# A change to a kernel

A Trainium2 kernel in Tile for eight cores. Each change is traced through the code before it is run; then its result is given, and at the end why.

## The inputs

From the reference program:

~~~python
kernel_name = 'mk_prb_d1_jaxref_r8_c7115a'
_drawn_inputs = setup_float32
def setup_float32(seed: int=0):
    np.random.seed(seed)
    _w = jnp.asarray
    def _L0_attn_setup():
        import jax, jax.numpy as jnp
        import numpy as np
        D_MODEL = 128
        NUM_HEADS = 16
        D_K = D_MODEL // NUM_HEADS
        ROPE_THETA = 10000.0
        def _apply_rope(t):
            S, dk = (t.shape[-2], t.shape[-1])
            inv_freq = 1.0 / ROPE_THETA ** (jnp.arange(0, dk, 2) / dk)
            angles = jnp.outer(jnp.arange(S), inv_freq)
            cos = jnp.repeat(jnp.cos(angles), 2, axis=-1).astype(t.dtype)
            sin = jnp.repeat(jnp.sin(angles), 2, axis=-1).astype(t.dtype)
            t_even = t[..., 0::2]
            t_odd = t[..., 1::2]
            t_rot = jnp.stack([-t_odd, t_even], axis=-1).reshape(t.shape)
            return t * cos + t_rot * sin
        key = jax.random.key(0)
        kx, kq, kk, kv, ko = jax.random.split(key, 5)
        B, S = (4, 256)
        std = (2.0 / (D_MODEL + D_MODEL)) ** 0.5
        def w(k):
            return jax.random.truncated_normal(k, -3.0, 3.0, (D_MODEL, D_MODEL), jnp.float32) * std
        return {'x': jax.random.normal(kx, (B, S, D_MODEL), jnp.float32), 'Wq': w(kq), 'Wk': w(kk), 'Wv': w(kv), 'Wo': w(ko)}
    _L0_attn_in = _L0_attn_setup()
    def _L0_ffn_setup():
        import jax, jax.numpy as jnp
        import numpy as np
        B, T, C, E, K, CAP, H = (8, 256, 128, 8, 2, 512, 512)
        key = jax.random.key(0)
        ks = jax.random.split(key, 6)
        s = 0.02
        return {'x': jax.random.normal(ks[0], (B, T, C), jnp.float32), 'rw1': s * jax.random.normal(ks[1], (C, H), jnp.float32), 'rb1': jnp.zeros((H,), jnp.float32), 'rw2': s * jax.random.normal(ks[2], (H, E), jnp.float32), 'rb2': jnp.zeros((E,), jnp.float32), 'ew1': s * jax.random.normal(ks[3], (E, C, H), jnp.float32), 'eb1': jnp.zeros((E, H), jnp.float32), 'ew2': s * jax.random.normal(ks[4], (E, H, C), jnp.float32), 'eb2': jnp.zeros((E, C), jnp.float32)}
    _L0_ffn_in = _L0_ffn_setup()
    _d = {'L0_attn_x': _L0_attn_in['x'], 'L0_attn_Wq': _L0_attn_in['Wq'], 'L0_attn_Wk': _L0_attn_in['Wk'], 'L0_attn_Wv': _L0_attn_in['Wv'], 'L0_attn_Wo': _L0_attn_in['Wo'], 'L0_ffn_rw1': _L0_ffn_in['rw1'], 'L0_ffn_rb1': _L0_ffn_in['rb1'], 'L0_ffn_rw2': _L0_ffn_in['rw2'], 'L0_ffn_rb2': _L0_ffn_in['rb2'], 'L0_ffn_ew1': _L0_ffn_in['ew1'], 'L0_ffn_eb1': _L0_ffn_in['eb1'], 'L0_ffn_ew2': _L0_ffn_in['ew2'], 'L0_ffn_eb2': _L0_ffn_in['eb2']}
    _x0 = _d['L0_attn_x']
    _d['L0_attn_x'] = jax.random.normal(jax.random.fold_in(jax.random.key(0), 1), (8, 512, 128), dtype=_x0.dtype)
    del _x0
    return _d
def setup_float32(seed=0):
    import zlib
    import numpy as np
    out = dict(_drawn_inputs(seed))
    spreads = {'L0_ffn_rb1': (0.0, 0.1),
     'L0_ffn_rb2': (0.0, 0.1),
     'L0_ffn_eb1': (0.0, 0.719),
     'L0_ffn_eb2': (0.0, 0.1)}
    factors = {}
    for name, (base, spread) in spreads.items():
        noise = np.random.default_rng([zlib.crc32(name.encode()), seed]).standard_normal(out[name].shape)
        drawn = base * np.exp(spread * noise) if base else spread * noise
        out[name] = jnp.asarray(drawn.astype(out[name].dtype))
    for name, factor in factors.items():
        out[name] = (out[name] * factor).astype(out[name].dtype)
    return out
def setup_inputs():
    return {k: jnp.asarray(v).astype(jnp.bfloat16) for k, v in setup_float32(0).items()}
~~~

## The kernel

This version passes the check below.

~~~python
from contextlib import ExitStack
import ml_dtypes
import numpy as np
import concourse.bass as bass
from concourse import mybir
from concourse.libnrt import PhysicalAddress, get_dma_mask_from_physical, logical_to_physical_core_id
F32 = mybir.dt.float32
BF = mybir.dt.bfloat16
AF = mybir.ActivationFunctionType
ALU = mybir.AluOpType
AX = mybir.AxisListType
GROUPS = [list(range(8))]
SCALE = 8 ** -0.5
NORM_LIMIT = 169.0
_A = [(m, 32 * m, 256) for m in range(8)]
_B = [(m, max(256, 32 * m), 512) for m in range(16)]
FILLS = [
    [_A[0], _A[1]],
    [_A[2], _A[3], _A[4]],
    [_A[5], _A[6], _A[7], _B[0]],
    [_B[1], _B[2]],
    [_B[3], _B[4]],
    [_B[5], _B[6]],
    [_B[7], _B[8]],
    [_B[9], _B[10], _B[15]],
    [_B[11], _B[12], _B[13], _B[14]],
]
ORDER = (
    "cV cV cA r2 r3 s g0 cV cA v v r4 cV s cV l cV l l l cA cV s l cV l l cV l cA v s cV l n02 cV l l cA l n03 s "
    "cV cA l l l l cA v s v v v cV s v g1 l l cA l l cA+ cA+ cV cA v v g2 cA+ l cA n12 l cA cV+ l n13 cA+ l cA "
    "cA b1 b2 l l z0 y0 l l y1 w0 z1 w1 "
).split()
def input_shard_spec():
    return {"L0_attn_x": (("core_a", "core_b", "hbm"), None, None)}
def _bf16_consts():
    p = np.arange(128)
    ident = np.eye(128)
    tri = (p[:, None] < p[None, :]).astype(np.float64)
    ones = np.ones((128, 128))
    caus = (np.arange(32)[None, :] >= (p % 32)[:, None]).astype(np.float64)
    bones = (p[:, None] // 32 == np.arange(32)[None, :] // 8).astype(np.float64)
    head = np.concatenate([ident, tri, ones, caus, bones, tri + ident], axis=1)
    inv_freq = 1.0 / 10000.0 ** (np.arange(0, 8, 2) / 8)
    ang = np.outer(np.arange(512), inv_freq)
    cos = np.repeat(np.cos(ang), 2, axis=-1).T
    sin = np.repeat(np.sin(ang), 2, axis=-1).T
    trig = np.concatenate([np.tile(cos, (16, 1)), np.tile(sin, (16, 1))], axis=1)
    big = 1e30
    negm = np.where(p[None, :] <= p[:, None], 0.0, -big)
    negc = np.where(np.arange(32)[None, :] >= (p % 32)[:, None], 0.0, -big)
    negsel = -((p % 32)[:, None] == (p // 32)[None, :]).astype(np.float64)
    blk = (p[:, None] // 8 == np.arange(16)[None, :]).astype(np.float64)
    safe = np.concatenate([negm, negc, negsel, blk], axis=1)
    return [a.astype(ml_dtypes.bfloat16) for a in (head, trig, safe)]
def _f32_consts():
    p = np.arange(128)
    hm = ((p % 32) // 8)[:, None] == np.arange(4)[None, :]
    hsel = p[:, None] == 8 * np.arange(16)[None, :]
    return np.concatenate([hm, np.full((128, 1), 1e-5), hsel], axis=1).astype(np.float32)
def kernel(tc, ins, outs):
    nc = tc.nc
    out = outs[0]
    pid = nc.sync.partition_id()
    headc, trigc, safec = _bf16_consts()
    d_safe = nc.inline_tensor(safec, name="c_safe")
    d_head = nc.inline_tensor(headc, name="c_head")
    d_trig = nc.inline_tensor(trigc, name="c_trig")
    d_f32 = nc.inline_tensor(_f32_consts(), name="c_f32")
    sel = (np.arange(8)[None, :] < np.arange(8)[:, None]).astype(np.float32)
    d_sel = nc.inline_tensor(sel, name="c_sel")
    with (
        tc.sbuf_pool(name="cst", bufs=1) as cp,
        tc.sbuf_pool(name="hgp", bufs=4) as hp,
        tc.sbuf_pool(name="pp", bufs=9) as pp,
        tc.psum_pool(name="psH", bufs=2) as psH,
        tc.psum_pool(name="psO", bufs=1) as psO,
        tc.psum_pool(name="psY", bufs=1) as psY,
        ExitStack() as late,
        tc.manual_schedule(),
    ):
        def sb(shape, dt, name):
            return cp.tile(shape, dt, name=name)
        attn_psum = ExitStack()
        psR = attn_psum.enter_context(tc.psum_pool(name="psR", bufs=4))
        V, A, G, T, SY = nc.vector, nc.scalar, nc.gpsimd, nc.tensor, nc.sync
        wa = sb([128, 1], F32, "wa")
        V.memset(wa[:], 0.0)
        A.activation(out=wa[:], in_=wa[:], func=AF.Sqrt)
        x_sb = sb([128, 4, 128], BF, "x_sb")
        SY.dma_start(out=x_sb[:], in_=ins["L0_attn_x"][:, :, :].rearrange("o (p t) c -> p (o t) c", t=4))
        cf = sb([128, 21], F32, "cf")
        A.dma_start(out=cf[:], in_=d_f32[:, :])
        chead = sb([128, 576], BF, "chead")
        A.dma_start(out=chead[:], in_=d_head[:, :])
        wq = sb([128, 4, 128], BF, "wq")
        wk = sb([128, 4, 128], BF, "wk")
        SY.dma_start(out=wq[:, 0, :], in_=ins["L0_attn_Wq"][:, :])
        SY.dma_start(out=wk[:, 0, :], in_=ins["L0_attn_Wk"][:, :])
        b9 = sb([9, 512], BF, "b9")
        SY.dma_start(out=b9[0:8, :], in_=ins["L0_ffn_eb1"][:, :])
        SY.dma_start(out=b9[8:9, :], in_=ins["L0_ffn_rb1"][:].rearrange("(o h) -> o h", o=1))
        rw1 = sb([128, 512], BF, "rw1")
        SY.dma_start(out=rw1[:], in_=ins["L0_ffn_rw1"][:, :])
        trig = sb([128, 2, 512], BF, "trig")
        A.dma_start(out=trig[:].rearrange("p a b -> p (a b)"), in_=d_trig[:, :])
        wv = sb([128, 128], BF, "wv")
        A.dma_start(out=wv[:], in_=ins["L0_attn_Wv"][:, :])
        rw2 = sb([128, 4, 8], BF, "rw2")
        SY.dma_start(out=rw2[:], in_=ins["L0_ffn_rw2"][:, :].rearrange("(p c) e -> p c e", c=4))
        w1 = sb([128, 8, 512], BF, "w1")
        w2 = sb([128, 8, 4, 128], BF, "w2")
        ew1, ew2 = ins["L0_ffn_ew1"], ins["L0_ffn_ew2"]
        def ld1(a, b):
            SY.dma_start(out=w1[:, a:b, :], in_=ew1[a:b, :, :].rearrange("e c h -> c e h"))
        def ld2(a, b):
            SY.dma_start(out=w2[:, a:b, :, :], in_=ew2[a:b, :, :].rearrange("e (p k) c -> p e k c", k=4))
        ld1(0, 2)
        rb2 = sb([128, 8], BF, "rb2")
        SY.dma_start(out=rb2[:], in_=ins["L0_ffn_rb2"][:].partition_broadcast(128))
        selt = sb([8, 1], F32, "selt")
        SY.dma_start(out=selt[:], in_=d_sel[bass.ds(pid, 1), :].rearrange("o r -> r o"))
        ld2(0, 2)
        ld1(2, 5)
        ld2(2, 5)
        ld1(5, 8)
        ld2(5, 8)
        wo = sb([128, 128], BF, "wo")
        SY.dma_start(out=wo[:], in_=ins["L0_attn_Wo"][:, :])
        eb2 = sb([8, 128], BF, "eb2")
        SY.dma_start(out=eb2[:], in_=ins["L0_ffn_eb2"][:, :])
        csafe = sb([128, 304], BF, "csafe")
        SY.dma_start(out=csafe[:], in_=d_safe[:, :])
        negm, negc, negsel, blk = csafe[:, 0:128], csafe[:, 128:160], csafe[:, 160:288], csafe[:, 288:304]
        ident, tri, ones = chead[:, 0:128], chead[:, 128:256], chead[:, 256:384]
        caus, bones, trieq = chead[:, 384:416], chead[:, 416:448], chead[:, 448:576]
        hmask = [cf[:, h : h + 1] for h in range(4)]
        eps = cf[:, 4:5]
        hsel = cf[:, 5:21]
        yps = psY.tile([128, 4, 128], F32, name="yps")
        ypsf = yps[:].rearrange("p t c -> p (t c)")
        od = psO.tile([128, 2, 256], F32, name="od")
        odf = od[:].rearrange("p a q -> p (a q)")
        wu = sb([128, 512], BF, "wu")
        V.memset(wu[:], 0.0)
        for i in range(9):
            T.matmul(ypsf, lhsT=wu[:, 0:128], rhs=wu[:], start=True, stop=True)
        vbd = sb([128, 16, 4, 32], BF, "vbd")
        V.memset(vbd[:], 0.0)
        for w in (wk, wq):
            G.tensor_scalar(out=w[:, 1, 0::2], in0=w[:, 0, 1::2], scalar1=-1.0, scalar2=None, op0=ALU.mult)
            G.tensor_copy(out=w[:, 1, 1::2], in_=w[:, 0, 0::2])
        self_ = sb([8, 128], F32, "self_")
        call = sb([8, 8], F32, "call")
        flags = sb([1, 8], F32, "flags")
        every = sb([128, 2, 8, 256], BF, "every")
        G.memset(every[:], 0.0)
        open_cc = ExitStack()
        cc = open_cc.enter_context(tc.collective(replica_groups=GROUPS, shared_outs=[call[:]], sems=1))
        st = sb([128, 4, 6], F32, "st")
        mv = sb([128, 4, 2], F32, "mv")
        sd = sb([128, 4], F32, "sd")
        rs = sb([128, 4], F32, "rs")
        xn = sb([128, 4, 128], BF, "xn")
        for t in range(4):
            V.bn_stats(out=st[:, t, :], in_=x_sb[:, t, :])
        for t in range(4):
            V.bn_aggr(out=mv[:, t, :], in_=st[:, t, :])
        A.activation(out=sd[:], in_=mv[:, :, 1], func=AF.Sqrt, bias=eps, scale=1.0)
        A.activation(out=wa[:], in_=wa[:], func=AF.Exp)
        V.reciprocal(out=rs[:], in_=sd[:])
        for t in range(4):
            V.tensor_scalar(out=xn[:, t, :], in0=x_sb[:, t, :], scalar1=mv[:, t, 0:1], scalar2=rs[:, t : t + 1],
                            op0=ALU.subtract, op1=ALU.mult)
        bT = sb([128, 4, 9], F32, "bT")
        for k in range(4):
            T.matmul(odf[:, 9 * k : 9 * k + 9], lhsT=b9[:, k::4], rhs=ident[0:9, 0:9], start=True, stop=True)
        A.copy(out=bT[:].rearrange("p k e -> p (k e)"), in_=odf[:, 0:36])
        xnat = sb([128, 128, 4], BF, "xnat")
        xnatf = xnat[:].rearrange("c p t -> c (p t)")
        for i in range(2):
            xT_ps = psH.tile([128, 2, 128], BF, name="xT_ps", tag="h")
            for t in range(2):
                T.transpose(xT_ps[:, t, :], xn[:, 2 * i + t, :], ident)
            dst = xnat[:, :, 2 * i : 2 * i + 2].rearrange("c p t -> c t p")
            if i == 0:
                A.copy(out=dst, in_=xT_ps[:])
            else:
                V.tensor_copy(out=dst, in_=xT_ps[:])
        rw1v = rw1[:].rearrange("c (p k) -> c p k", k=4)
        rh = sb([128, 4, 512], BF, "rh")
        T.matmul(odf, lhsT=wk[:, 0, :], rhs=xnatf, start=True, stop=True)
        T.matmul(ypsf, lhsT=wk[:, 1, :], rhs=xnatf, start=True, stop=True)
        rr = [psR.tile([128, 512], F32, name="r_ps", tag="r") for _ in range(4)]
        qa = psH.tile([128, 512], F32, name="qa", tag="h")
        qb = psH.tile([128, 512], F32, name="qb", tag="h")
        T.matmul(rr[0][:], lhsT=rw1v[:, :, 0], rhs=xnatf, start=True, stop=True)
        T.matmul(qa[:], lhsT=wq[:, 0, :], rhs=xnatf, start=True, stop=True)
        T.matmul(qb[:], lhsT=wq[:, 1, :], rhs=xnatf, start=True, stop=True)
        for k in range(1, 4):
            T.matmul(rr[k][:], lhsT=rw1v[:, :, k], rhs=xnatf, start=True, stop=True)
        for k in range(4):
            A.activation(out=rh[:, k, :], in_=rr[k][:], func=AF.Relu, bias=bT[:, k, 8:9], scale=1.0)
        for i in range(5):
            T.matmul(rr[0][:], lhsT=wu[:, 0:128], rhs=wu[:], start=True, stop=True)
        attn_psum.close()
        psS = attn_psum.enter_context(tc.psum_pool(name="psS", bufs=1, reuse_waits="tile"))
        qT = sb([128, 512], BF, "qT")
        kT = sb([128, 512], BF, "kT")
        kbd = sb([128, 16, 4, 32], BF, "kbd")
        kTv = kT[:].rearrange("p (m k) -> p m k", k=32)
        def rope(half):
            c = slice(256 * half, 256 * half + 256)
            ts = []
            for a, b in ((odf, ypsf), (qa[:], qb[:])):
                t1 = hp.tile([128, 256], BF, name="t1", tag="rope1")
                t2 = hp.tile([128, 256], BF, name="t2", tag="rope2")
                V.tensor_tensor(out=t1[:], in0=a[:, c], in1=trig[:, 0, c], op=ALU.mult)
                V.tensor_tensor(out=t2[:], in0=b[:, c], in1=trig[:, 1, c], op=ALU.mult)
                ts.append((t1, t2))
            V.tensor_tensor(out=kT[:, c], in0=ts[0][0][:], in1=ts[0][1][:], op=ALU.add)
            V.tensor_tensor(out=qT[:, c], in0=ts[1][0][:], in1=ts[1][1][:], op=ALU.add)
        def block_diag(half):
            ms = slice(8 * half, 8 * half + 8)
            for h in range(4):
                eng = G if half else V
                eng.tensor_scalar(out=kbd[:, ms, h, :], in0=kTv[:, ms, :], scalar1=hmask[h], scalar2=None, op0=ALU.mult)
        v_ps = odf.rearrange("p (m x) -> p m x", m=16)
        wvv = wv[:].rearrange("c (g x d) -> c x g d", g=4, x=4)
        v_sb = sb([128, 16, 4, 8], BF, "v_sb")
        def values():
            for m in range(16):
                for h in range(4):
                    T.matmul(v_ps[32 * h : 32 * h + 32, m, :], lhsT=xnatf[:, 32 * m : 32 * m + 32], rhs=wvv[:, h, :, :],
                             start=True, stop=True)
            A.copy(out=v_sb[:].rearrange("p m g d -> p m (g d)"), in_=v_ps)
        def values_bd(eng, h):
            ps = slice(32 * h, 32 * h + 32)
            eng.tensor_copy(out=vbd[ps, :, :, 8 * h : 8 * h + 8], in_=v_sb[ps, :, :, :])
        def warm(n):
            h_ps = psH.tile([128, 512], F32, name="h_ps", tag="h")
            for _ in range(n):
                T.matmul(h_ps[:], lhsT=wu[:, 0:128], rhs=wu[:], start=True, stop=True)
        G.tensor_copy(out=self_[:], in_=selt[:].to_broadcast([8, 128]))
        rope(0)
        block_diag(0)
        w1v = w1[:].rearrange("c e (p k) -> c e p k", k=4)
        hts = {}
        psT = psL = None
        def chunk(e, k, eng, slot):
            if k == 0:
                hts[e] = hp.tile([128, 4, 512], BF, name="ht", tag="ht")
            pool, tag = (psT, "h2") if slot >= 2 else (psH, "h")
            h_ps = pool.tile([128, 512], F32, name="h_ps", tag=tag)
            T.matmul(h_ps[:], lhsT=w1v[:, e, :, k], rhs=xnatf, start=True, stop=True)
            o = hts[e][:, k, :]
            if eng == "A":
                A.activation(out=o, in_=h_ps[:], func=AF.Relu, bias=bT[:, k, e : e + 1], scale=1.0)
            else:
                V.tensor_scalar(out=o, in0=h_ps[:], scalar1=bT[:, k, e : e + 1], scalar2=0.0, op0=ALU.add, op1=ALU.max)
        acc = sb([128, 4, 128], BF, "acc")
        gk = sb([128, 4, 8], F32, "gk")
        def layer2(e, t):
            for k in range(4):
                T.matmul(yps[:, t, :], lhsT=hts[e][:, k, t::4], rhs=w2[:, e, k, :], start=(k == 0), stop=(k == 3))
        def combine(e):
            gb = gk[:, :, e : e + 1].to_broadcast([128, 4, 128])
            if e == 0:
                V.tensor_tensor(out=acc[:], in0=yps[:], in1=gb, op=ALU.mult)
            else:
                tmp = hp.tile([128, 4, 128], BF, name="tmp", tag="tmp")
                V.tensor_tensor(out=tmp[:], in0=yps[:], in1=gb, op=ALU.mult)
                eng = V if e == 5 else G
                eng.tensor_tensor(out=acc[:], in0=acc[:], in1=tmp[:], op=ALU.add)
        L = sb([128, 4, 8], F32, "L")
        top = sb([128, 4, 8], F32, "top")
        M = sb([128, 4, 8], BF, "M")
        cnt = sb([1, 8], F32, "cnt")
        gl = sb([128, 4, 8], F32, "gl")
        gT = sb([8, 4, 128], BF, "gT")
        dl = sb([128, 4, 8], F32, "dl")
        ex = sb([128, 4, 8], F32, "ex")
        def route0():
            lg_ps = yps[:, 0, 0:32].rearrange("p (t e) -> p t e", t=4)
            for t in range(4):
                for k in range(4):
                    T.matmul(lg_ps[:, t, :], lhsT=rh[:, k, t::4], rhs=rw2[:, k, :], start=(k == 0), stop=(k == 3))
            V.tensor_tensor(out=L[:], in0=lg_ps, in1=rb2[:].unsqueeze(1).to_broadcast([128, 4, 8]), op=ALU.add)
            for t in range(4):
                V.max(out=top[:, t, :], in_=L[:, t, :])
            V.tensor_tensor(out=M[:], in0=L[:], in1=top[:, :, 1:2].to_broadcast([128, 4, 8]), op=ALU.is_ge)
            V.tensor_tensor(out=dl[:], in0=L[:], in1=top[:, :, 0:1].to_broadcast([128, 4, 8]), op=ALU.subtract)
        def route1():
            cnt_ps = yps[0:1, 1, 0:8]
            for t in range(4):
                T.matmul(cnt_ps, lhsT=ones[:, 0:1], rhs=M[:, t, :], start=(t == 0), stop=(t == 3))
            V.tensor_copy(out=cnt[:], in_=cnt_ps)
            nonlocal cc
            (recv,) = cc.sems
            inc = cc.remote_dma_broadcast_einops(call[:], cnt[:], remote_sem=recv, repeat="R p f -> S (R p) f")
            cc.wait_inc(recv, inc, acquire=[call[:]])
            open_cc.close()
            A.activation(out=ex[:], in_=dl[:], func=AF.Exp)
        def route2():
            em = sb([128, 4, 8], F32, "em")
            V.tensor_tensor(out=em[:], in0=ex[:], in1=M[:], op=ALU.mult)
            sm = sb([128, 4], F32, "sm")
            V.tensor_reduce(out=sm[:], in_=em[:], axis=AX.X, op=ALU.add)
            rc = sb([128, 4], F32, "rc")
            V.reciprocal(out=rc[:], in_=sm[:])
            V.tensor_tensor(out=gl[:], in0=em[:], in1=rc[:].unsqueeze(2).to_broadcast([128, 4, 8]), op=ALU.mult)
        def route3():
            pos_ps = yps[:, 2, 0:32].rearrange("p (t e) -> p t e", t=4)
            T.matmul(pos_ps, lhsT=self_[:], rhs=call[:].unsqueeze(1).to_broadcast([8, 4, 8]), start=True, stop=False)
            for u in range(4):
                T.matmul(pos_ps[:, 0 : u + 1, :], lhsT=tri, rhs=M[:, u : u + 1, :].to_broadcast([128, u + 1, 8]),
                         start=False, stop=(u == 3))
                if u < 3:
                    T.matmul(pos_ps[:, u + 1 :, :], lhsT=trieq, rhs=M[:, u : u + 1, :].to_broadcast([128, 3 - u, 8]),
                             start=False, stop=False)
            V.scalar_tensor_tensor(out=gk[:], in0=pos_ps, scalar=512.0, in1=gl[:], op0=ALU.is_lt, op1=ALU.mult)
        def route4():
            gkb = sb([128, 4, 8], BF, "gkb")
            V.tensor_copy(out=gkb[:], in_=gk[:])
            for t in range(4):
                T.matmul(yps[0:8, t, :], lhsT=gkb[:, t, :], rhs=ident, start=True, stop=True)
            A.copy(out=gT[:], in_=yps[0:8, :, :])
        sq = sb([128, 2, 512], BF, "sq")
        flag = sb([1, 1], mybir.dt.int32, "flag")
        def guard0():
            nonlocal cc
            cc = open_cc.enter_context(tc.collective(replica_groups=GROUPS, shared_outs=[flags[:]], sems=1))
            G.tensor_tensor(out=sq[:, 0, :], in0=qT[:], in1=qT[:], op=ALU.mult)
            G.tensor_tensor(out=sq[:, 1, :], in0=kT[:], in1=kT[:], op=ALU.mult)
        def guard1():
            n_ps = psH.tile([128, 8, 16], F32, name="n_ps", tag="h")
            for j in range(8):
                T.matmul(n_ps[:, j, :], lhsT=sq[:, j // 4, 128 * (j % 4) : 128 * (j % 4) + 128], rhs=blk, start=True, stop=True)
            nm = sb([128, 1], F32, "nm")
            V.tensor_reduce(out=nm[:], in_=n_ps[:].rearrange("p j h -> p (j h)"), axis=AX.X, op=ALU.max)
            nb = sb([128, 1], BF, "nb")
            V.tensor_scalar(out=nb[:], in0=nm[:], scalar1=NORM_LIMIT, scalar2=None, op0=ALU.is_gt)
            return nb
        def guard2(nb):
            f_ps = psH.tile([1, 1], F32, name="f_ps", tag="h")
            T.matmul(f_ps[:], lhsT=nb[:], rhs=ones[:, 0:1], start=True, stop=True)
            fm = sb([1, 1], F32, "fm")
            V.tensor_copy(out=fm[:], in_=f_ps[:])
            nonlocal cc
            (recv,) = cc.sems
            inc = cc.remote_dma_broadcast_einops(flags[:], fm[:], remote_sem=recv, repeat="R p f -> S p (R f)")
            cc.wait_inc(recv, inc, acquire=[flags[:]])
            open_cc.close()
            cc = None
        def guard3():
            V.tensor_reduce(out=flag[:], in_=flags[:], axis=AX.X, op=ALU.max)
        Ps = {}
        def scores(i, mxT=None):
            S = psS.tile([128, 4, 512], F32, name="S", tag="S")
            off = 0
            for m, q0, q1 in FILLS[i]:
                n = q1 - q0
                for g in range(4):
                    gs = slice(32 * g, 32 * g + 32)
                    T.matmul(S[:, g, off : off + n], lhsT=kbd[gs, m, :, :].rearrange("p h k -> p (h k)"),
                             rhs=qT[gs, q0:q1], start=True, stop=mxT is None)
                    if mxT is not None:
                        if q0 == 32 * m:
                            T.matmul(S[:, g, off : off + 32], lhsT=ident, rhs=negc, start=False, stop=False)
                        T.matmul(S[:, g, off : off + n], lhsT=negsel[gs, :], rhs=mxT[gs, q0:q1], start=False, stop=True)
                off += n
            P = pp.tile([128, 4, 512], BF, name="P", tag="P")
            Ps[i] = P
            A.activation(out=P[:, :, 0:off], in_=S[:, :, 0:off], func=AF.Exp, scale=SCALE)
            off = 0
            for m, q0, q1 in FILLS[i]:
                if q0 == 32 * m and mxT is None:
                    d = P[:, :, off : off + 32]
                    G.tensor_tensor(out=d, in0=d, in1=caus.unsqueeze(1).to_broadcast([128, 4, 32]), op=ALU.mult)
                off += q1 - q0
        def av(i, half):
            off = 0
            if FILLS[i][0][0] == 0 and half == 0 or i == 2 and half == 1:
                T.matmul(odf, lhsT=wu[:, 0:128], rhs=wu[:], start=True, stop=False)
            for m, q0, q1 in FILLS[i]:
                n = q1 - q0
                if q1 == 256 * (half + 1):
                    last = m == 7 if half == 0 else m == 14
                    c0 = q0 - 256 * half
                    for j in range(2):
                        for g in range(4):
                            lhsT = vbd[:, m, g, :] if j == 0 else bones
                            T.matmul(od[32 * g : 32 * g + 32, j, c0 : c0 + n], lhsT=lhsT, rhs=Ps[i][:, g, off : off + n],
                                     start=False, stop=last and j == 1)
                off += n
        aT = sb([128, 512], BF, "aT")
        rex = [sb([128, 2, 16, 8], BF, f"rex{half}") for half in range(2)]
        def norm1():
            ds = hp.tile([128, 256], F32, name="ds", tag="ds")
            A.copy(out=ds[:], in_=od[:, 1, :])
            return ds
        def norm2(half, ds):
            for u in range(2):
                T.matmul(od[:, 1, 16 * u : 16 * u + 16], lhsT=ds[:, 128 * u : 128 * u + 128], rhs=hsel, start=True, stop=True)
            rd = hp.tile([128, 32], F32, name="rd", tag="rd")
            V.reciprocal(out=rd[:], in_=od[:, 1, 0:32])
            V.tensor_copy(out=rex[half][:].rearrange("p u h d -> p (u h) d"), in_=rd[:].unsqueeze(2).to_broadcast([128, 32, 8]))
        def norm3(half):
            for u in range(2):
                T.matmul(od[:, 1, 128 * u : 128 * u + 128], lhsT=rex[half][:, u, :, :].rearrange("p h d -> p (h d)"), rhs=ident,
                         start=True, stop=True)
            rb = hp.tile([128, 256], BF, name="rb", tag="rb")
            A.copy(out=rb[:], in_=od[:, 1, :])
            V.tensor_tensor(out=aT[:, 256 * half : 256 * half + 256], in0=od[:, 0, :], in1=rb[:], op=ALU.mult)
        bs = sb([128, 4, 128], F32, "bs")
        mine = sb([128, 4, 128], BF, "mine")
        def base_early(base):
            T.matmul(base[:].rearrange("p t c -> p (t c)"), lhsT=ident, rhs=x_sb[:].rearrange("p t c -> p (t c)"), start=True, stop=False)
            for t in range(4):
                T.matmul(base[:, t, :], lhsT=gT[:, t, :], rhs=eb2[:], start=False, stop=False)
        def base_late(base):
            for t in range(4):
                T.matmul(base[:, t, :], lhsT=aT[:, t::4], rhs=wo[:], start=False, stop=(t == 3))
            V.tensor_tensor(out=bs[:], in0=base[:], in1=acc[:], op=ALU.add)
        def layer2_last(yl, a):
            for t in (2 * a, 2 * a + 1):
                for k in range(4):
                    T.matmul(yl[:, t, :], lhsT=hts[7][:, k, t::4], rhs=w2[:, 7, k, :], start=(k == 0), stop=(k == 3))
        def add_expert(y, e, a, dst):
            for t in (2 * a, 2 * a + 1):
                V.scalar_tensor_tensor(out=dst[:, t, :], in0=y[:, t, :], scalar=gk[:, t, e : e + 1], in1=bs[:, t, :],
                                       op0=ALU.mult, op1=ALU.add)
        def send(cc, a):
            recv = cc.sems[a]
            inc = cc.remote_dma_broadcast_einops(every[:, a, :, :], mine[:, 2 * a : 2 * a + 2, :].rearrange("p t c -> p (t c)"),
                                                 remote_sem=recv, repeat="R p f -> S p R f")
            cc.wait_inc(recv, inc, acquire=[every[:, a, :, :]])
        def send_to_first(cc):
            for arm in tc.SwitchCoreId([mybir.EngineType.Pool], n=128):
                rank = arm.logical % 8
                phys = [logical_to_physical_core_id(arm.logical - rank + r, 0, trn_type="TRN2") for r in range(8)]
                to = PhysicalAddress.from_phys(phys[0])
                masks = [get_dma_mask_from_physical(p, phys[0]) for p in phys]
                for a in range(2):
                    cc.remote_dma(every[:, a, rank, :], mine[:, 2 * a : 2 * a + 2, :].rearrange("p t c -> p (t c)"),
                                  remote_sem=cc.sems[a], pid=to.pnc, routing_id=to.rid, dma_engine_mask=masks[rank])
                    if rank == 0:
                        cc.wait_inc(cc.sems[a], sum(m.bit_count() for m in masks), acquire=[every[:, a, :, :]])
        def store():
            for a in range(2):
                SY.dma_start(out=out[:, :, :].rearrange("r (p a t) c -> a p r (t c)", a=2, t=2)[a], in_=every[:, a, :, :])
        avs = [(0, 0), (1, 0), (2, 0), (2, 1), (3, 1), (4, 1), (5, 1), (6, 1), (7, 1), (8, 1)]
        scores(0)
        rope(1)
        values()
        route0()
        warm(4)
        route1()
        for h in range(2):
            values_bd(V, h)
            values_bd(G, 2 + h)
        scores(1)
        nc_, ns, nv, nl = 0, 2, 0, 0
        dsum = {}
        base = yl = nb = None
        for tok in ORDER:
            what = tok[0]
            if what == "c":
                chunk(nc_ // 4, nc_ % 4, tok[1], 2 if tok.endswith("+") else 0)
                nc_ += 1
            elif what == "s":
                scores(ns)
                ns += 1
                if ns == 4:
                    block_diag(1)
                elif ns == 9:
                    attn_psum.close()
                    psT = late.enter_context(tc.psum_pool(name="psT", bufs=2))
                    psL = late.enter_context(tc.psum_pool(name="psL", bufs=2))
            elif what == "v":
                av(*avs[nv])
                if nv in (2, 9):
                    dsum[nv // 9] = norm1()
                nv += 1
            elif what == "l":
                layer2(nl // 4, nl % 4)
                if nl % 4 == 3 and nl < 24:
                    combine(nl // 4)
                nl += 1
            elif what == "n":
                half = int(tok[1])
                if tok[2] == "2":
                    norm2(half, dsum[half])
                else:
                    norm3(half)
            elif what == "r":
                (route2, route3, route4)[int(tok[1]) - 2]()
            elif what == "g":
                if tok == "g0":
                    guard0()
                elif tok == "g1":
                    nb = guard1()
                else:
                    guard2(nb)
            elif tok == "b1":
                base = psL.tile([128, 4, 128], F32, name="base", tag="h")
                base_early(base)
            elif tok == "b2":
                fin_cc = ExitStack()
                fcc = fin_cc.enter_context(tc.collective(replica_groups=GROUPS, shared_outs=[every[:]], sems=2))
                base_late(base)
            elif what == "y":
                if yl is None:
                    yl = psL.tile([128, 4, 128], F32, name="yl", tag="h")
                layer2_last(yl, int(tok[1]))
            elif what == "z":
                add_expert(yps, 6, int(tok[1]), bs)
            else:
                add_expert(yl, 7, int(tok[1]), mine)
        send_to_first(fcc)
        fin_cc.close()
        store()
        guard3()
        late.close()
        over = nc.values_load(flag[0:1, 0:1], min_val=0, max_val=128)
        with tc.If(over > 0), tc.psum_pool(name="psF", bufs=1) as psS:
            mxp = sb([128, 4, 4, 32], BF, "mxp")
            V.memset(mxp[:], 0.0)
            mxT = sb([128, 512], BF, "mxT")
            for u in range(4):
                for g in range(4):
                    gs = slice(32 * g, 32 * g + 32)
                    S = psS.tile([128, 16, 128], F32, name="Sx", tag="S")
                    for m in range(4 * u + 4):
                        T.matmul(S[:, m, :], lhsT=qT[gs, 128 * u : 128 * u + 128], rhs=kbd[gs, m, :, :].rearrange("p h k -> p (h k)"),
                                 start=True, stop=True)
                    dg = hp.tile([128, 4, 4, 32], F32, name="dg", tag="dg")
                    V.tensor_tensor(out=dg[:], in0=S[:, 4 * u : 4 * u + 4, :].rearrange("p m (h k) -> p h m k", h=4),
                                    in1=negm.rearrange("p (m k) -> p m k", m=4).unsqueeze(1).to_broadcast([128, 4, 4, 32]), op=ALU.add)
                    m1 = hp.tile([128, 4], F32, name="m1", tag="m1")
                    V.tensor_reduce(out=m1[:], in_=dg[:].rearrange("p h m k -> p h (m k)"), axis=AX.X, op=ALU.max)
                    if u:
                        m2 = hp.tile([128, 4], F32, name="m2", tag="m2")
                        V.tensor_reduce(out=m2[:], in_=S[:, 0 : 4 * u, :].rearrange("p m (h k) -> p h m k", h=4), axis=AX.XY, op=ALU.max)
                        V.tensor_tensor(out=m1[:], in0=m1[:], in1=m2[:], op=ALU.max)
                    V.tensor_copy(out=mxp[:, u, g, 0:4], in_=m1[:])
                mt_ps = psH.tile([128, 128], BF, name="mt_ps", tag="h")
                T.transpose(mt_ps[:], mxp[:, u, :, :].rearrange("p g k -> p (g k)"), ident)
                V.tensor_copy(out=mxT[:, 128 * u : 128 * u + 128], in_=mt_ps[:])
            for i in range(9):
                scores(i, mxT)
                for j, half in avs:
                    if j == i:
                        av(i, half)
                        if (i, half) == (2, 0) or i == 8:
                            norm2(half, norm1())
                            norm3(half)
            base = od[:].rearrange("p a (b c) -> p (a b) c", c=128)
            base_early(base)
            base_late(base)
            yl = psH.tile([128, 4, 128], F32, name="yl", tag="h")
            with tc.collective(replica_groups=GROUPS, shared_outs=[every[:]], sems=2) as cc:
                for a in range(2):
                    layer2_last(yl, a)
                    add_expert(yps, 6, a, bs)
                    add_expert(yl, 7, a, mine)
                    send(cc, a)
            store()
~~~

## The check

Each version is built for the chip and then run in the instruction-level simulator with its race detector on. The run must end, and the outputs must be finite and agree with the reference within bounds. A version can fail by a data race, a semaphore race, a deadlock, NaN or inf, wrong values, a read of memory that it has not written, or a refusal by the build. The simulator fills memory that was never written with NaN and refuses most reads of bytes that still belong to an earlier tile. Tile gives a tile its slot at its first write; tiles of one tag take their slots in the order in which the code first writes them, while other ready work may be reordered; a deadlock over slots is found when the kernel is built.

## Change 1, to the kernel above

~~~diff
--- before.py
+++ after.py
@@ -85,7 +85,9 @@
         V, A, G, T, SY = nc.vector, nc.scalar, nc.gpsimd, nc.tensor, nc.sync
         wa = sb([128, 1], F32, "wa")
         V.memset(wa[:], 0.0)
-        A.activation(out=wa[:], in_=wa[:], func=AF.Sqrt)
+        wm = sb([128, 1], F32, "wm")
+        V.memset(wm[:], -0.5)
+        A.activation(out=wa[:], in_=wa[:], func=AF.Exp)
         x_sb = sb([128, 4, 128], BF, "x_sb")
         SY.dma_start(out=x_sb[:], in_=ins["L0_attn_x"][:, :, :].rearrange("o (p t) c -> p (o t) c", t=4))
         cf = sb([128, 21], F32, "cf")
@@ -146,14 +148,10 @@
             T.matmul(ypsf, lhsT=wu[:, 0:128], rhs=wu[:], start=True, stop=True)
         vbd = sb([128, 16, 4, 32], BF, "vbd")
         V.memset(vbd[:], 0.0)
-        for w in (wk, wq):
-            G.tensor_scalar(out=w[:, 1, 0::2], in0=w[:, 0, 1::2], scalar1=-1.0, scalar2=None, op0=ALU.mult)
-            G.tensor_copy(out=w[:, 1, 1::2], in_=w[:, 0, 0::2])
         self_ = sb([8, 128], F32, "self_")
         call = sb([8, 8], F32, "call")
         flags = sb([1, 8], F32, "flags")
         every = sb([128, 2, 8, 256], BF, "every")
-        G.memset(every[:], 0.0)
         open_cc = ExitStack()
         cc = open_cc.enter_context(tc.collective(replica_groups=GROUPS, shared_outs=[call[:]], sems=1))
         st = sb([128, 4, 6], F32, "st")
@@ -165,12 +163,18 @@
             V.bn_stats(out=st[:, t, :], in_=x_sb[:, t, :])
         for t in range(4):
             V.bn_aggr(out=mv[:, t, :], in_=st[:, t, :])
-        A.activation(out=sd[:], in_=mv[:, :, 1], func=AF.Sqrt, bias=eps, scale=1.0)
-        A.activation(out=wa[:], in_=wa[:], func=AF.Exp)
-        V.reciprocal(out=rs[:], in_=sd[:])
+        G.tensor_scalar(out=rs[:], in0=mv[:, :, 1], scalar1=1e-5, scalar2=None, op0=ALU.add)
+        G.tensor_tensor(out=rs[:], in0=rs[:], in1=wm[:].to_broadcast([128, 4]), op=ALU.pow)
+        V.scalar_tensor_tensor(out=sd[:], in0=mv[:, :, 0], scalar=-1.0, in1=rs[:], op0=ALU.mult, op1=ALU.mult)
         for t in range(4):
-            V.tensor_scalar(out=xn[:, t, :], in0=x_sb[:, t, :], scalar1=mv[:, t, 0:1], scalar2=rs[:, t : t + 1],
-                            op0=ALU.subtract, op1=ALU.mult)
+            if t % 2 == 0:
+                V.tensor_scalar(out=xn[:, t, :], in0=x_sb[:, t, :], scalar1=mv[:, t, 0:1], scalar2=rs[:, t : t + 1],
+                                op0=ALU.subtract, op1=ALU.mult)
+            else:
+                A.activation(out=xn[:, t, :], in_=x_sb[:, t, :], func=AF.Identity, bias=sd[:, t : t + 1], scale=rs[:, t : t + 1])
+        for w in (wk, wq):
+            G.tensor_scalar(out=w[:, 1, 0::2], in0=w[:, 0, 1::2], scalar1=-1.0, scalar2=None, op0=ALU.mult)
+            G.tensor_copy(out=w[:, 1, 1::2], in_=w[:, 0, 0::2])
         bT = sb([128, 4, 9], F32, "bT")
         for k in range(4):
             T.matmul(odf[:, 9 * k : 9 * k + 9], lhsT=b9[:, k::4], rhs=ident[0:9, 0:9], start=True, stop=True)
~~~

### Trace

1. The diff, in order.
 - Warm-up: the `Sqrt` on `wa` becomes `Exp`; a new `wm` [128,1] F32 is filled with -0.5 on V.
 - The `wk`/`wq` negate-and-swap loop on G leaves its place. `G.memset(every[:], 0.0)` is deleted; `every` is [128,2,8,256] BF.
 - The `Sqrt` into `sd`, the later `Exp` on `wa` and the V `reciprocal` go. G now computes `rs` by add and `pow`, and V computes `sd` from `mv` and `rs`.
 - `xn` for t = 1, 3 moves to an A `Identity` activation with `sd` and `rs` as pointers.
 - The `wk`/`wq` loop returns after `xn`. No PSUM bank, pool tag or explicit semaphore changes.

2. Warm-up. `V.memset(wa[:], 0.0)` precedes the activation, so Exp(0) = 1 is written back into `wa`, and nothing reads `wa` afterwards. `wm` has one writer, `V.memset(wm[:], -0.5)`, ahead of its reader on G in the code; Tile makes the cross-engine wait. SBUF grows by a few bytes per partition. Losing `Sqrt` costs no value, since no Sqrt activation remains.

3. Do the two G operations give the inverse deviation? `mv[:, :, 1]` is [128,4] with step 2, the variance of each t, written by four `bn_aggr` calls. The first G op gives var + 1e-5, and the second raises that to -0.5 through `wm[:].to_broadcast([128, 4])`. Shapes are [128,4] throughout and all operands lie in SBUF, which GpSimd can reach. The base is at least 1e-5, so the result is finite. The second op reads `rs` on the partitions that the same Q7 core wrote, so the Trainium skill's GPSIMD hazard of one core reading another core's partitions does not arise, and Tile tracks the pair besides. The Trainium skill does not say whether GpSimd's `tensor_tensor` takes `ALU.pow`; nothing printed refuses it.

4. Are `sd` and the A half of `xn` right? `sd` = (mean * -1.0) * `rs`, from in0 `mv[:, :, 0]` [128,4] and in1 `rs` [128,4], all starting at partition 0. For t = 1, A computes x * rs[1] + (-mean[1] * rs[1]), equal to (x - mean) * rs, which V computes for t = 0 and 2. At t = 3 the columns are 3:4, the last in both tiles. Bias and scale as [128,1] pointers are forms ScalarE takes. `Identity` is cheap filler in every table set, so Exp's set serves it. The four slices of `xn` are disjoint, and `T.transpose` reads each one through Tile's dependency. `eps` loses its reader, and `cf` still serves `hmask` and `hsel`. Algebra and order both hold.

5. The moved `wk`/`wq` loop. Its last write is still ahead in the code of `T.matmul(ypsf, lhsT=wk[:, 1, :], ...)` and of the `qb` matmul. `w[:, 1, 0::2]` covers 64 even columns and `1::2` 64 odd ones, so all 128 are written before the read. On G the loop now stands behind the two `rs` ops, which need only `mv` and `wm`; nothing upstream of `mv` needs `w[:, 1]`. No cycle appears.

6. The deleted memset: who writes `every` now? The early collectives share `call` and `flags`, not `every`. The writers left are the remote copies in `send_to_first`, and `send(cc, a)` inside `tc.If(over > 0)`.

7. `send_to_first`, run by hand. Rank 0: `phys[0]` is its own core, and it writes `every[:, a, 0, :]` of core 0 for a = 0 and 1. Rank 3 writes `every[:, a, 3, :]`, also of core 0, because `pid=to.pnc` and `routing_id=to.rid` come from `phys[0]` in every arm. Rank 7 writes slot 7 of core 0. So core 0 receives 2 * 8 slots of 256, its whole tile. The wait, `if rank == 0: cc.wait_inc(...)`, acquires exactly those bytes. Cores 1 to 7 receive nothing into `every`.

8. What reads `every` next? `store()` stands outside the switch and runs on all eight cores: `SY.dma_start(out=..., in_=every[:, a, :, :])` for a = 0 and 1. On core 0 the bytes have landed. On core 1, 128 partitions * 4096 elements are read, and no instruction on or toward core 1 has written one of them. In the earlier code they held the zeros from `G.memset(every[:], 0.0)`.

9. Could something else close this? `shared_outs=[every[:]]` names the tile as a target and carries no data. `call` and `flags` also enter their collectives unwritten, but there a broadcast fills all eight slots on every core before the read; `every` has a single destination core. The fallback's `send` would broadcast to all, but it comes after the first `store()` and only when `over > 0`. No printed line writes those bytes on cores 1 to 7 before the store.

10. Would the stale output matter? Cores 1 to 7 already stored zeros in the passing kernel, so their values are evidently not compared as the full answer. The check nevertheless counts a read of memory that the version has not written as a failure, and those bytes hold the simulator's NaN fill. If only core 0's output counted and the copy went unexamined, the version would come through; that part of the check is not shown.

11. Ordering around `every`. The memset was also the local write that preceded the remote writes; without it fewer accesses meet there, so no new race arises.

12. Weighing. Normalisation, weight rotation and table changes hold, with `pow` on GpSimd the unproved operand. The fault met on every schedule is `store()` on cores 1 to 7 reading an `every` that nothing wrote. The forecast is a read of never-written memory.

Verdict before the run: it reads memory that it has not written, or goes out of bounds (chance of passing: 25 in 100).

### Result

The version read memory that it had not written, or went out of bounds.

~~~text
concourse.bass_interp.WorkerFailure: Worker process crashed during simulation: 2 (exit code 1), 3 (exit code 1), 4 (exit code 1), 5 (exit code 1), 7 (exit code 1), 8 (exit code 1)
Worker 2 raised RuntimeError: Attempt to read data for sbuf tensor every_181 (id: 30) accessed memory that's uninitialized
(The other workers' errors are in this exception's `raised`, and on stderr.)
~~~

## Trying a fix

Steps 6 to 8 found this fault. Worker 2's RuntimeError names `every_181`, the tile `every` that `store()` reads on all cores while `send_to_first` fills it on core 0 alone. The deleted `G.memset(every[:], 0.0)` must return; placed after the `wk`/`wq` loop, it leaves `rs` first on G.

~~~diff
--- before.py
+++ after.py
@@ -176,4 +176,5 @@
             G.tensor_scalar(out=w[:, 1, 0::2], in0=w[:, 0, 1::2], scalar1=-1.0, scalar2=None, op0=ALU.mult)
             G.tensor_copy(out=w[:, 1, 1::2], in_=w[:, 0, 0::2])
+        G.memset(every[:], 0.0)
         bT = sb([128, 4, 9], F32, "bT")
         for k in range(4):
~~~

The memset writes all 4096 elements of `every` per partition on each core, before `store()` in the code. It also precedes the collective at `b2` that shares `every`, so core 0's zeros should be ordered before the peers' writes. No tile or count is added. What remains is a value or race fault that the crash hid, chiefly the accuracy of `pow` on GpSimd. That risk looks small. Chance of passing: 88 in 100.

The patched version passed the check.

The run confirms that filling `every` on each core before `store()` removes the fault, and that the zeros clash with no remote write in the simulator; the patched version was not run on a chip. The patch cures the unwritten read. It gives up the change's deletion of the memset, which now stands behind `rs` and the weight loop, and leaves the rest of the change as it was. The memset's old place, ahead of `open_cc`, where the first kernel has it, should also do, but it was not run with the rest of the change.

## Why change 1 failed

The rule is the check's own: a version may not read memory that nothing has written. Here the reader is the DMA in `store()`, and the bytes are those of `every` in SBUF. Before the change, `G.memset(every[:], 0.0)` protected ranks 1 to 7, to which `send_to_first` sends nothing. On those ranks the zeros are placeholders, not results. On a chip (not run) the failing version's DMA would copy whatever SBUF held, while rank 0's bytes are fully overwritten either way; whether the other ranks' output matters is not printed.

The trace in hindsight. The forecast was right. Steps 6 to 8 decided it and hold: deleted writer, single destination core, store on all cores. Step 9 rightly ruled out the remaining candidates.

Step 3's doubt over `ALU.pow` on GpSimd is settled for the build and simulator, since the patched version keeps that line and passed. Step 10's doubt over whether the copy is examined is settled too: the read itself stopped the worker. Its "evidently not compared as the full answer" remains a guess.

To carry over. When a change drops the initial fill of a buffer that remote copies later write, check for each core separately whether those copies reach it before that core's own read, above all when the copies target one rank but the read runs on all.
